# A change to a kernel

A Trainium2 kernel in raw Bass. Each change is traced through the code before it is run; then its result is given, and at the end why.

## The inputs

From the reference program:

~~~python
kernel_name = 'mk_seq_preln_d1_jaxref_r2_9c740d'
~~~

The reference program's inputs, by name, type and shape:

~~~text
L0_attn_x: float32 [8, 1024, 512]
L0_attn_W_DQ: float32 [512, 128]
L0_attn_W_UQ: float32 [128, 512]
L0_attn_W_QR: float32 [128, 256]
L0_attn_W_DKV: float32 [512, 128]
L0_attn_W_UK: float32 [128, 512]
L0_attn_W_UV: float32 [128, 512]
L0_attn_W_KR: float32 [512, 16]
L0_attn_W_O: float32 [512, 512]
L0_ffn_w_gate: float32 [1408, 512]
L0_ffn_w_up: float32 [1408, 512]
L0_ffn_w_down: float32 [512, 1408]
~~~

## The kernel

This version passes the check below. Parts that the changes do not touch are left out, as marked.

~~~python
from contextlib import ExitStack
import numpy as np
import concourse.bass as bass
from concourse import mybir
F32 = mybir.dt.float32
F32R = mybir.dt.float32r
I32 = mybir.dt.int32
U8 = mybir.dt.uint8
ALU = mybir.AluOpType
ACT = mybir.ActivationFunctionType
AX_X = mybir.AxisListType.X
P = 128
# ... lines 13 to 18 left out
NI = 4
GROUPS = HEADS // NI
# ... lines 21 to 36 left out
def own(eng, sem, count):
    eng.wait_ge(sem, count)
# ... lines 39 to 48 left out
def fp4_scales(dve, x, amax, scale, inv, sem, base):
    dve.tensor_reduce(amax, blocks_of(x), AX_X, ALU.max, apply_absolute_value=True).then_inc(sem, 1)
    own(dve, sem, base + 1)
    dve.tensor_scalar(scale, amax, SIXTH * MAGIC, MIN_SCALE * MAGIC, ALU.mult, ALU.max).then_inc(sem, 1)
    own(dve, sem, base + 2)
    dve.reciprocal(inv, scale).then_inc(sem, 1)
    own(dve, sem, base + 3)
# ... lines 56 to 60 left out
def fp4_half_scales(dve, x, amax, scale, inv, sem, base):
    dve.tensor_reduce(amax, blocks_of(x), AX_X, ALU.max, apply_absolute_value=True).then_inc(sem, 1)
    own(dve, sem, base + 1)
    dve.tensor_scalar(scale, amax, SIXTH / 2, MIN_SCALE / 2, ALU.mult, ALU.max).then_inc(sem, 1)
    own(dve, sem, base + 2)
    dve.reciprocal(inv, scale).then_inc(sem, 1)
    own(dve, sem, base + 3)
    dve.tensor_scalar(inv, inv, TIES / CODE_STEP, None, ALU.mult).then_inc(sem, 1)
def fp4_round(dve, y, big, tmp, sem, base):
    bits = big.bitcast(I32)
    dve.tensor_scalar(bits, bits, EXPONENT, TOP_MANTISSA, ALU.bitwise_and, ALU.bitwise_or).then_inc(sem, 1)
    own(dve, sem, base + 1)
    dve.scalar_tensor_tensor(out=tmp, in0=big, scalar=1.5, in1=y, op0=ALU.max, op1=ALU.add).then_inc(sem, 1)
    own(dve, sem, base + 2)
# ... lines 75 to 83 left out
class Front:
    def __init__(self, nc, ctx, t):
        def sb(name, shape, dt=F32):
            return ctx.enter_context(nc.sbuf_tensor("sb_" + name, shape, dt, side="right"))
        def sem(name):
            return ctx.enter_context(nc.semaphore(name))
# ... lines 90 to 121 left out
    def load_raw(self, sp, g):
        for k in range(2):
            sp.dma_start(self.kq_raw[:, k], self.t["kq"][k, bass.ds(g * NI, NI)].rearrange("i p t -> (i p) t")
                         ).then_inc(self.raw_loaded, 16)
    def load_queries(self, sp, g, done, qr):
        sp.dma_start(qr[:].bitcast(F32), self.t["rq"][bass.ds(g * NI, NI)].rearrange("i s f t -> (i s f) t")
# ... lines 128 to 133 left out
def projections(nc, t, B, front):
    with ExitStack() as ctx:
        def sb(name, shape, dt=F32):
            return ctx.enter_context(nc.sbuf_tensor("sb_" + name, shape, dt))
        def sem(name):
            return ctx.enter_context(nc.semaphore(name))
# ... lines 140 to 200 left out
        kq_v = t["kq"].rearrange("k (b m i) p t -> k b (i p) m t", m=GROUPS, i=NI)
# ... lines 202 to 215 left out
        def blocks(eng, body, peeled=1):
# ... lines 217 to 264 left out
            def body(n, b, half, last):
                def load_ahead(u):
                    if not (is_last(b) or half == 1 and isinstance(b, int) and b == B - 2):
                        sp.wait_ge(xin_free, (n + 2) * 2 + u + 1)
                        load_rows(b + 1 + half, 1 - half, u)
                cols = slice(half * BANK, (half + 1) * BANK)
                sp.wait_ge(rope_lo, n * 2 + 2 + 1)
                for s in range(2):
                    for copy in range(2):
                        sp.dma_start(t["kr"][s, b * 2 + copy, :, cols],
                                     kr_out[0:DR, half, s, :]).then_inc(stored[half], 16)
                for k, name in enumerate(("K1", "Q1")):
                    freed(sp, n, name)
                    sp.dma_start(kq_v[k, b, :, :, cols], kq_out[:, half, k]).then_inc(stored[half], 16)
                if not last:
                    sp.wait_ge(piece_ready, n + 1)
                    sp.dma_start(piece_in[:], t["w_all"][n + 1]).then_inc(piece_loaded, 16)
                if last:
                    return
                load_ahead(0)
                freed(sp, n, "V1")
                front.store_values(sp, b, half)
                load_ahead(1)
                sp.wait_ge(piece_done, n + 1)
                front.store_piece(sp, n)
                sp.wait_ge(rope_lo, n * 2 + 2 + 2)
                front.store_rope(sp, b, half)
                load_first_group(b, half)
            blocks(sp, body, 2)
        @block.gpsimd
        def _(pool):
# ... lines 296 to 298 left out
            def inverse_deviation(m):
# ... lines 300 to 303 left out
                own(pool, s_rstd, m * 2 + 2)
# ... lines 305 to 312 left out
            def body(n, b, half, last):
                for k, name in enumerate(("KR", "R")):
                    if name == "KR":
                        a, b_ = turned_kr[:, 0, :], turned_kr[:, 1, :]
                        hi, lo = kr_out[0:DR, half, 0, :], kr_out[0:DR, half, 1, :]
                    else:
                        a, b_ = turned[:, 0], turned[:, 1]
                        hi, lo = r_out[:, half, 0], r_out[:, half, 1]
                    (freed_last if last else freed)(pool, n, name)
                    pool.tensor_tensor(a, a, b_, ALU.add).then_inc(rope_sum, 1)
                    pool.wait_ge(rope_hi, n * 2 + k + 1)
                    pool.tensor_tensor(lo, a, hi, ALU.subtract).then_inc(rope_lo, 1)
                    if name == "KR" and not is_last(b):
                        inverse_deviation(n + 2)
# ... lines 327 to 354 left out
            def body(n, b, half, last):
                units = units_of(last)
                act.wait_ge(stored[half], b * STORES1 + STORES1)
                for name in units:
                    number = unit(n, units.index(name))
                    ps = ring[slot(units, name)]
                    if name[0] == "C":
                        act.wait_ge(ps_ready, number + 1)
                        act.copy(c_hi[:, int(name[1])], ps[:, 0]).then_inc(act_hi, 1)
                    elif name[0] == "X":
                        round_x(int(name[1]), number, slot(units, name))
                    elif name[0] in "KQ" and name != "KR":
                        k, m = "KQ".index(name[0]), int(name[1])
                        act.wait_ge(ps_ready, number + 1)
                        act.copy(kq_out[:, half, k, 2 * m:2 * m + 2, :], ps[:]).then_inc(act_free, 1)
                    elif name[0] == "V":
                        m = int(name[1])
                        act.wait_ge(ps_ready, number + 1)
                        act.copy(v_out[:, half, 2 * m:2 * m + 2, :], ps[:]).then_inc(act_free, 1)
                        if m == 1 and not is_last(b):
                            normalise(n + 2, 1)
                    if name == "Q1" and not is_last(b):
                        normalise(n + 2, 0)
                    if name == ("R" if last else "K1"):
                        act.wait_ge(rope_sum, n * 2 + 1)
                        act.copy(kr_out[0:DR, half, 0, :].bitcast(F32R), turned_kr[:, 0, :]).then_inc(rope_hi, 1)
                    if name == ("K1" if last else "V1"):
                        act.wait_ge(rope_sum, n * 2 + 2)
                        act.copy(r_out[:, half, 0].bitcast(F32R), turned[:, 0]).then_inc(rope_hi, 1)
            blocks(act, body)
        @block.vector
        def _(dve):
# ... lines 387 to 390 left out
            def row_stats(m):
# ... lines 392 to 395 left out
                own(dve, s_stat, m * 10 + 4)
# ... lines 397 to 399 left out
                own(dve, s_stat, m * 10 + 8)
# ... lines 401 to 403 left out
                dve.tensor_scalar(vareps[:], moments[:, :, 1], LN_EPS, None, ALU.add).then_inc(s_stat, 1)
            def rest_of_x(u, where, hi_count, free_count):
# ... lines 406 to 412 left out
                if u == 1:
                    own(dve, dve_free, free_count)
# ... lines 415 to 433 left out
            own(dve, s_wlo, 2)
            row_stats(1)
            y = blocks_of(piece_y[:])
            def quantise_first(n):
# ... lines 438 to 440 left out
                own(dve, piece_scaled, n * SCALES_STEPS + SCALES_STEPS)
# ... lines 442 to 444 left out
            def quantise_rest(n):
                own(dve, piece_ready, n + 1)
                dve.tensor_scalar(piece_big[:], piece_y[:], MAGIC, None, ALU.mult).then_inc(piece_magic, 1)
                own(dve, piece_magic, n + 1)
                fp4_round(dve, piece_y[:], piece_big[:], piece_tmp[:], piece_rounded, n * ROUND_STEPS)
                own(dve, piece_rounded, n * ROUND_STEPS + ROUND_STEPS)
                dve.tensor_tensor(y, y, spread(piece_scale[:], WP // QB), ALU.mult).then_inc(piece_done, 1)
            def body(n, b, half, last):
                units = units_of(last)
                his = [u for u in HI1 if u in units]
                for name in units:
                    number = unit(n, units.index(name))
                    ps = ring[slot(units, name)]
                    if name in HI1:
                        hi_count = n * len(HI1) + (2 + his.index(name) + 1)
                    if name[0] == "C":
                        k = int(name[1])
                        dve.wait_ge(act_hi, hi_count)
                        dve.tensor_tensor(c_lo[:, k], ps[:, 0], c_hi[:, k].bitcast(F32),
                                          ALU.subtract).then_inc(dve_free, 1)
                    elif name == "KR":
                        pos = slice(half * BANK, (half + 1) * BANK)
                        dve.wait_ge(ps_ready, number + 1)
                        dve.wait_ge(rope_lo, n * 2 + 1)
                        dve.tensor_tensor(turned_kr[:, 0, :], ps[0:DR, 0, :], rope[0:DR, 1, pos], ALU.mult)
                        dve.tensor_tensor(turned_kr[:, 1, :], ps[32:32 + DR, 0, :], rope[32:32 + DR, 3, pos],
                                          ALU.mult).then_inc(dve_free, 1)
                    elif name == "R":
                        pos = slice(half * BANK, (half + 1) * BANK)
                        dve.wait_ge(ps_ready, number + 1)
                        dve.wait_ge(rope_lo, n * 2 + 2)
                        dve.tensor_tensor(turned[:, 0], ps[:, 0, :].unsqueeze(1).to_broadcast([P, 2, BANK]),
                                          rope[:, 1:3, pos], ALU.mult)
                        dve.tensor_tensor(turned[:, 1], ps[:, 1, :].unsqueeze(1).to_broadcast([P, 2, BANK]),
                                          rope[:, 0:2, pos], ALU.mult).then_inc(dve_free, 1)
                        if not last:
                            quantise_rest(n)
                    elif name[0] == "X":
                        rest_of_x(int(name[1]), slot(units, name), hi_count,
                                  (n + 1) * len(FREED_BY_DVE) + (FREED_BY_DVE.index("X1") + 1))
                    if name == ("R" if last else "X1"):
                        if not is_last(b):
                            row_stats(n + 2)
                        quantise_first(n)
                        if last:
                            quantise_rest(n)
# ... lines 491 to 493 left out
        def _(pe):
# ... lines 495 to 510 left out
            def body(n, b, half, last):
                units = units_of(last)
                for place, name in enumerate(units):
                    number = unit(n, place)
                    ps = ring[slot(units, name)]
                    if place >= RING1:
                        before = units[place - RING1]
                        (freed_last if last and before in FREED_BY_DVE else freed)(pe, n, before)
                    else:
                        freed(pe, n - 1, UNITS1[place - RING1])
                    if name[0] == "X":
                        transposes(n + 1, int(name[1]), number, slot(units, name))
                        continue
                    xt = [(xt_hi[:, c, :], xt_lo[:, c, :]) for c in range(DC)]
                    ckv, cq = ((c_hi[:, k, :], c_lo[:, k, :]) for k in range(2))
                    if name[0] == "C":
                        if name == "C0":
                            pe.wait_ge(xt_done, n + 1)
                        k = 1 - int(name[1])
                        i = three(ps[:, 0, :], [(w(O_LAT + (2 * c + k) * P), xt[c]) for c in range(DC)])
                    elif name == "KR":
                        pe.wait_ge(s_wlo, 2)
                        i = three(ps[:, 0, :], [(w(O_KR + c * P), xt[c]) for c in range(DC)])
                    elif name[0] in "KQ":
                        if name in ("K0", "Q0") and not (last and name == "Q0"):
                            (freed_last if last else freed)(pe, n, "C0" if name == "K0" else "C1")
                        off, c = (O_UK, ckv) if name[0] == "K" else (O_UQ, cq)
                        for s in range(2):
                            i = three(ps[:, s, :], [(w(off + (2 * int(name[1]) + s) * P), c)])
                    elif name == "R":
                        if last:
                            freed_last(pe, n, "C1")
                        for k in range(2):
                            i = three(ps[:, k, :], [(w(O_QR + k * P), cq)])
                    else:
                        for s in range(2):
                            tok = slice((2 * int(name[1]) + s) * P, (2 * int(name[1]) + s + 1) * P)
                            i = three(ps[:, s, :], [((ckv[0][:, tok], ckv[1][:, tok]),
                                                     (w_hi[:, O_UV:O_QR], w_lo[:, O_UV:O_QR]))])
                    i.then_inc(ps_ready, 1)
            pe.wait_ge(s_wlo, 1)
            blocks(pe, body)
RING2 = 3
PROBS = 6
HALF = S // BANK
STEPS = [(half, j, max(0, P * (j - 4 * half))) for half in range(HALF) for j in range(4 * half + 4)]
NS = len(STEPS)
LOADS2 = 4 * 16
SUMS = [(4, 5), (6, 7)]
# ... lines 560 to 568 stand in the diff
FIRST_LATE = 28
LATE = {28: 7, 29: 8, 30: 9, 31: 10, 32: 2, 33: 1}
def slot_of(n):
    return LATE[n] if n >= FIRST_LATE else n % PREP_SLOTS
def used_in(n):
    return sum(slot_of(m) == slot_of(n) for m in range(n))
CHUNK = 2 * NI * S // P
class Ahead:
    def __init__(self, nc, ctx, t):
        def sb(name, shape, dt=F32):
            return ctx.enter_context(nc.sbuf_tensor("sb_" + name, shape, dt))
        def sem(name):
            return ctx.enter_context(nc.semaphore(name))
        self.ident = sb("ident3", [P, P])
        self.x1 = sb("x1", [P, 4, D])
        self.at_in = sb("at_in", [P, 2, GROUPS, P])
        self.inv_in = sb("inv_in", [P, GROUPS, P])
        self.chunk = sb("chunk", [P, CHUNK])
        self.stage = sb("stage", [P, PREP_SLOTS, D])
        self.wo_hi, self.wo_lo = (sb(f"wo_{x}", [P, GROUPS, D], F32R) for x in ("hi", "lo"))
        self.at_hi, self.at_lo = (sb(f"at_{x}", [P, GROUPS, P], F32R) for x in ("hi", "lo"))
        self.in_loaded = [sem(f"in_loaded{i}") for i in range(2)]
        self.x_loaded = [sem(f"ffn_x_loaded{i}") for i in range(2)]
        self.loads = [sem(f"prep_loaded{i}") for i in range(PREP_SLOTS + LATE_SLOTS)]
        self.pv_done = sem("pv_done")
        self.denoms_done = sem("denoms_done")
        self.ps_od = ctx.enter_context(nc.psum_tensor("ps_od", [P, 2, BANK], F32))
        self.s_id = sem("prep_ident")
        self.s_wo = sem("prep_wo")
        self.s_wo_hi = sem("prep_wo_hi")
        self.s_wo_lo = sem("prep_wo_lo")
        self.inv_loaded = sem("inv_loaded")
        self.at_divided = sem("at_divided")
        self.chunk_loaded = sem("chunk_loaded")
        self.chunk_inverted = sem("chunk_inverted")
        self.chunk_stored = sem("chunk_stored")
        self.at_rounded = sem("at_rounded")
        self.at_rest = sem("at_rest")
        self.at_v = t["at"].rearrange("(b g) p (j q) -> b j p g q", g=GROUPS, q=P)
        self.x_v = t["x"].rearrange("b (j p) d -> b j p d", p=P)
        self.dn, self.dinv = t["dn"], t["dinv"]
        self.inv_v = t["dinv"].rearrange("a p c -> (a p c)").rearrange("(b g i j q) -> b j i g q", g=GROUPS, i=NI, q=P,
                                                                      j=TILES)
        self.mats = [t["wq_all"].rearrange("a b c -> (a b c)")[m * F * D:(m + 1) * F * D]
                     .rearrange("(r c) -> r c", c=(D, D, F)[m]) for m in range(3)]
# ... lines 614 to 623 left out
    def load_inverse(self, sp, b, j):
        b, j = (b + 1, j - TILES) if j >= TILES else (b, j)
        for i in range(NI):
            sp.dma_start(self.inv_in[i * DH:(i + 1) * DH],
                         self.inv_v[b, j, i].unsqueeze(0).to_broadcast([DH, GROUPS, P])).then_inc(self.inv_loaded, 16)
    def divide_tile(self, pool, i, inverses, loads):
        pool.wait_ge(self.in_loaded[i], loads)
        pool.wait_ge(self.inv_loaded, inverses)
        at = self.at_in[:, i]
        pool.tensor_tensor(at, at, self.inv_in[:], ALU.mult).then_inc(self.at_divided, 1)
# ... lines 634 to 640 left out
        m, r, a, w = self.jobs[n]
        sp.dma_start(to[:, 0:w], self.mats[m][r * P:(r + 1) * P, a:a + w]).then_inc(self.loads[slot_of(n)], 16)
def attention(nc, t, B, front, ahead):
    with ExitStack() as ctx:
        def sb(name, shape, dt=F32):
            return ctx.enter_context(nc.sbuf_tensor("sb_" + name, shape, dt))
        def sem(name):
            return ctx.enter_context(nc.semaphore(name))
        scores = [ctx.enter_context(nc.psum_tensor(f"scores{i}", [P, 2, BANK], F32)) for i in range(RING2)]
        ps_o, ps_d = ahead.ps_od[:, 0, :], ahead.ps_od[:, 1, :]
        bound, ones, s_cst = front.bound, front.ones, front.s_cst
        split0 = [sb(f"{x}0", [P, S], F32R) for x in ("k_hi", "k_lo", "q_hi", "q_lo")]
        split1 = [sb(f"{x}1", [P, S], F32R) for x in ("k_hi", "k_lo", "q_hi", "q_lo")]
        low_probs = sb("probs", [P, PROBS - 2, NI, BANK])
        high_probs = front.r_out.rearrange("p h s c t -> p h (s c) t")
        k_hi, k_lo, q_hi, q_lo = ([split0[x], split1[x]] for x in range(4))
        kq_raw = front.kq_raw
        qr = [front.qr, sb("qr1", [P, S], F32R)]
        kr_hi = [front.kr_hi, sb("kr_hi1", [P, S], F32R)]
        kr_lo = [front.kr_lo, sb("kr_lo1", [P, S], F32R)]
        v_sb = [front.v, sb("v1", [P, S // P, P])]
        added = front.v_out
        o_sb = sb("o", [P, HALF, BANK])
        d_sb = sb("d", [P, BANK])
        WP = t["w_all"].shape[-1]
        w_in, w_sb, w_big, w_tmp = front.piece_in, front.piece_y, front.piece_big, front.piece_tmp
        w_amax, w_scale, w_inv = front.piece_amax, front.piece_scale, front.piece_inv
        w_loaded = sem("w_loaded2")
        w_scaled = sem("w_scaled")
        w_y = sem("w_y")
        w_magic = sem("w_magic")
        w_rounded = sem("w_rounded")
        w_done = sem("w_done")
        w_stored = sem("w_stored2")
        raw_loaded = front.raw_loaded
        raw_rounded = sem("raw_rounded")
        raw_split = sem("raw_split")
        loaded = front.loaded
        half_stored = STORES1 * (B + 1)
        sc_ready = sem("sc_ready")
        sc_free = sem("sc_free")
        clipped = sem("clipped")
        summed = sem("summed")
        pv_done = ahead.pv_done
        denoms_done = ahead.denoms_done
# ... lines 686 to 691 stand in the diff
        G2 = 2 * B
        def probs(k):
            k = k % PROBS
            return low_probs[:, k] if k < PROBS - 2 else high_probs[:, k - (PROBS - 2)]
        def groups(eng, body):
            body(0, 0, True, False)
            body(0, 1, False, False)
            if G2 > 2:
                with eng.Fori(1, G2 - 1, 1) as it2:
                    body(it2, 0, False, False)
                    body(it2, 1, False, False)
            body(G2 - 1, 0, False, False)
            body(G2 - 1, 1, False, True)
        def following(it2, s):
            return (it2, 1) if s == 0 else (it2 + 1, 0)
        def preceding(it2, s):
            return (it2, 0) if s == 1 else (it2 - 1, 1)
        def step_no(it2, s, k):
            return it2 * (2 * NS) + (s * NS + k)
        def half_no(it2, s, half):
            return it2 * 4 + (2 * s + half)
        def sums(it2, s, n):
            return it2 * (4 * len(SUMS)) + (s * len(SUMS) + n) * 2
        def denom_no(it2, s, n):
            return it2 * (2 * len(DENOMS)) + (s * len(DENOMS) + n)
        def totals(it2, s):
            return it2 * 4 + s * 2
        block = ctx.enter_context(nc.Block())
        @block.sync
        def _(sp):
            def load_raw(it2, s):
                g = it2 * 2 + s
                sp.wait_ge(raw_split, g * 2 + 2)
                front.load_raw(sp, g)
            def load(it2, s):
                g = it2 * 2 + s
                for hl, kr in enumerate((kr_hi, kr_lo)):
                    front.load_key(sp, hl, it2, loaded[s], kr[s])
                front.load_values(sp, g, loaded[s], v_sb[s])
                front.load_queries(sp, g, loaded[s], qr[s])
            def load_piece(it2):
                sp.dma_start(w_in[:], t["w_all"][2 * B + it2]).then_inc(w_loaded, 16)
            def store_piece(it2):
                sp.wait_ge(w_done, it2 + 1)
                sp.dma_start(t["wq_all"][2 * B + it2], w_sb[:]).then_inc(w_stored, 16)
            def store(it2, s, half):
# ... lines 738 to 746 left out
            load_raw(0, 1)
            load_piece(0)
            for h in range(HALF):
                sp.wait_ge(front.stored[h], half_stored)
            load(0, 1)
            def body(it2, s, first, last):
                if not first:
                    store(*preceding(it2, s), 1)
                    if not last:
                        sp.wait_ge(pv_done, step_no(it2, s, 0) + PROBS)
                        load(*following(it2, s))
                if s == 1 and not (isinstance(it2, int) and it2 == 0):
                    sp.wait_ge(ahead.chunk_stored, it2 * 16 + 16)
                    for h in range(HALF):
                        sp.wait_ge(d_stored[h], it2 * 32 + 16)
                    ahead.load_chunk(sp, it2 - 1)
                if not (isinstance(it2, int) and it2 == G2 - 1):
                    load_raw(it2 + 1, s)
                if last:
                    sp.dma_start(ahead.ident[:], t["ident"]).then_inc(ahead.s_id, 16)
                    sp.dma_start(ahead.x1[:], t["W_O"].rearrange("(c p) n -> p c n", p=P)).then_inc(ahead.s_wo, 16)
                    for h in range(HALF):
                        sp.wait_ge(at_stored[h], 16 * (GROUPS + 1))
                    ahead.load_tile(sp, 0, 0)
                    sp.wait_ge(ahead.chunk_stored, 4 * 16)
                    ahead.load_inverse(sp, 0, 0)
                    ahead.load_tile(sp, 0, 1)
                    for n in range(PREP_SLOTS):
                        ahead.load_job(sp, n, ahead.stage[:, n])
                    sp.wait_ge(ahead.at_divided, 1)
                    ahead.load_inverse(sp, 0, 1)
                store(it2, s, 0)
                if s == 1 and not (isinstance(it2, int) and it2 == 0):
                    sp.wait_ge(ahead.chunk_inverted, it2)
                    ahead.store_chunk(sp, it2 - 1)
                if s == 0:
                    if not (isinstance(it2, int) and it2 == G2 - 1):
                        sp.wait_ge(w_y, it2 + 1)
                        load_piece(it2 + 1)
                else:
                    store_piece(it2)
            groups(sp, body)
            sp.wait_ge(w_stored, 16 * (G2 + 1))
            for h in range(HALF):
                sp.wait_ge(at_stored[h], 16 * (2 * G2 + 1 - h))
                sp.wait_ge(d_stored[h], 16 * (2 * G2 + 1 - h))
# ... lines 793 to 799 stand in the diff
            act.sem_inc(o_free, 1)
            act.sem_inc(d_free, 1)
            act.sem_inc(ahead.chunk_stored, 32)
            def round_raw(it2, s, k):
                act.wait_ge(raw_loaded, it2 * 64 + (s * 32 + 32))
                act.copy((k_hi, q_hi)[k][s][:], kq_raw[:, k]).then_inc(raw_rounded, 1)
            for h in range(HALF):
                act.sem_inc(at_stored[h], 16)
                act.sem_inc(d_stored[h], 16)
            act.sem_inc(w_stored, 16)
            def exponentials(it2, s, k, first, between=None):
                number = step_no(it2, s, k)
                off = STEPS[k][2]
                if first and PROBS - 2 <= k < PROBS:
                    act.wait_ge(front.stored[k - (PROBS - 2)], half_stored)
                act.wait_ge(pv_done, number + 1)
                if k >= PROBS and k - PROBS in DENOMS:
                    act.wait_ge(denoms_done, denom_no(it2, s, DENOMS.index(k - PROBS) + 1))
                if k < PROBS and k - PROBS + NS in DENOMS and not first:
                    act.wait_ge(denoms_done, denom_no(*preceding(it2, s), DENOMS.index(k - PROBS + NS) + 1))
                for n, x in enumerate(SUMS):
                    if k - PROBS in x:
# ... lines 822 to 827 stand in the diff
                                   scores[(2 * k + pair) % RING2][:, :, off:BANK], ACT.Exp,
                                   scale=SCALE).then_inc(sc_free, 1)
                    if pair == 0 and between is not None:
                        copy_out(*between)
            def copy_denominators(it2, s, half):
                act.wait_ge(denoms_done, denom_no(it2, s, len(DENOMS) if half else DENOMS_HALF))
                act.wait_ge(d_stored[1 - half], it2 * 32 + (s * 16 + 16 + 16 * half))
                act.copy(d_sb[:], ps_d).then_inc(d_free, 1)
            def copy_out(it2, s, half):
                act.wait_ge(pv_done, step_no(it2, s, NS if half else 4) + PROBS)
                act.wait_ge(at_stored[half], it2 * 32 + (s * 16 + 16))
                act.copy(o_sb[:, half, :], ps_o).then_inc(o_free, 1)
            round_raw(0, 0, 0)
            round_raw(0, 0, 1)
            exponentials(0, 0, 0, True)
            def body(it2, s, first, last):
                for k in range(NS):
                    between = None
                    if k == 0 and not first:
                        between = (*preceding(it2, s), 1)
                    if k == 4:
                        between = (it2, s, 0)
                    if k + 1 < NS:
                        exponentials(it2, s, k + 1, first, between)
                    elif not last:
                        exponentials(*following(it2, s), 0, False)
                    if k == 0 and not first:
                        copy_denominators(*preceding(it2, s), 1)
                    if k == DENOM_STEP:
                        copy_denominators(it2, s, 0)
                    if k in (1, 2) and not last:
                        round_raw(*following(it2, s), k - 1)
                    if k == 2 and s == 1:
                        act.wait_ge(w_y, it2 + 1)
                        act.mul(w_big[:], w_sb[:], MAGIC).then_inc(w_magic, 1)
                    if last and 7 <= k < 7 + GROUPS:
                        if k == 7:
                            act.wait_ge(ahead.s_wo, 16)
                        act.copy(ahead.wo_hi[:, k - 7], ahead.x1[:, k - 7]).then_inc(ahead.s_wo_hi, 1)
                    if last and k == 9:
                        act.wait_ge(ahead.at_divided, 1)
                        act.copy(ahead.at_hi[:], ahead.at_in[:, 0]).then_inc(ahead.at_rounded, 1)
            groups(act, body)
        @block.vector
        def _(dve):
            dve.wait_ge(s_cst, 3)
            def clip(it2, s, k):
                number = step_no(it2, s, k)
                half, j, off = STEPS[k]
                dve.wait_ge(sc_free, number * 2 + (2 + RING2))
                if j >= 4 * half:
                    pr = probs(k)[:, :, off:off + P]
                    i = dve.scalar_tensor_tensor(out=pr, in0=pr, scalar=P_MIN,
                                                 in1=bound[:].unsqueeze(1).to_broadcast([P, NI, P]),
# ... lines 882 to 885 left out
                if off_rest < BANK:
                    pr = probs(k)[:, :, off_rest:BANK]
                    i = dve.tensor_scalar(pr, pr, P_MAX, P_MIN, ALU.min, ALU.max)
                i.then_inc(clipped, 1)
            def add_up(it2, s, n, pair, first):
                a, b = SUMS[n]
                own(dve, clipped, step_no(it2, s, b) + 1)
                if not first:
                    dve.wait_ge(denoms_done, denom_no(it2, s, 0))
                heads = slice(2 * pair, 2 * pair + 2)
                dve.tensor_tensor(added[:, n, heads], probs(a)[:, heads], probs(b)[:, heads],
                                  ALU.add).then_inc(summed, 1)
            def add_sums(it2, s, pair):
                own(dve, summed, sums(it2, s, 1) + (pair + 1))
                heads = slice(2 * pair, 2 * pair + 2)
                dve.tensor_tensor(added[:, 0, heads], added[:, 0, heads], added[:, 1, heads], ALU.add).then_inc(total, 1)
# ... lines 902 to 913 left out
            def body(it2, s, first, last):
# ... lines 915 to 918 left out
                for k in range(NS):
                    if k + 1 < NS:
# ... lines 921 to 933 left out
                    elif k == 1 and s == 0:
                        own(dve, w_scaled, scaled + 1)
                        dve.tensor_scalar(w_scale[:], w_amax[:], SIXTH * MAGIC, MIN_SCALE * MAGIC, ALU.mult,
                                          ALU.max).then_inc(w_scaled, 1)
                    elif k == 4 and s == 1:
                        if not last:
                            rest_of_raw(*following(it2, s), 1)
                        own(dve, w_rounded, rounded + 1)
                        dve.scalar_tensor_tensor(out=w_tmp[:], in0=w_big[:], scalar=1.5, in1=w_sb[:], op0=ALU.max,
                                                 op1=ALU.add).then_inc(w_rounded, 1)
                    elif k == 2 and s == 0:
                        own(dve, w_scaled, scaled + 2)
                        dve.reciprocal(w_inv[:], w_scale[:]).then_inc(w_scaled, 1)
                    elif k == 10 and s == 1:
                        add_sums(it2, s, 1)
                        own(dve, w_rounded, rounded + 2)
                        dve.scalar_tensor_tensor(out=w_sb[:], in0=w_big[:], scalar=1.5, in1=w_tmp[:], op0=ALU.max,
                                                 op1=ALU.subtract, reverse1=True).then_inc(w_rounded, 1)
                    elif k == 3:
                        if not last:
                            rest_of_raw(*following(it2, s), 0)
                        own(dve, w_scaled, scaled + 3)
# ... lines 956 to 959 left out
                    elif k == 5:
                        add_up(it2, s, 0, 0, first)
                    elif k == 6:
                        add_up(it2, s, 0, 1, first)
                    elif k == 7:
                        add_up(it2, s, 1, 0, first)
                    elif k == 8:
                        add_up(it2, s, 1, 1, first)
# ... lines 968 to 974 left out
                    elif k == 11 and s == 0:
                        own(dve, w_scaled, scaled + 4)
                        if first:
                            dve.wait_ge(front.piece_stored, 16 * (2 * B + 1))
                        dve.wait_ge(w_stored, it2 * 16 + 16)
                        dve.tensor_tensor(w, blocks_of(w_in[:]), spread(w_inv[:], WP // QB), ALU.mult).then_inc(w_y, 1)
                    elif k == 11:
                        own(dve, w_rounded, rounded + 3)
                        dve.tensor_tensor(w, w, spread(w_scale[:], WP // QB), ALU.mult).then_inc(w_done, 1)
                    if last and k >= NS - GROUPS:
                        rest_of_wo(k - (NS - GROUPS))
            groups(dve, body)
        @block.tensor
        def _(pe):
            pe.sem_inc(pv_done, PROBS)
            pe.wait_ge(s_cst, 3)
            for n in range(WARM_UP):
                pe.matmul(ps_d[0:DH, 0:DH], ones[:], bound[:, 0:DH], start=True, stop=True)
            def score(it2, s, k):
                number = step_no(it2, s, k)
                half, j, off = STEPS[k]
                if k == 0:
                    pe.wait_ge(loaded[s], it2 * LOADS2 + LOADS2)
                    pe.wait_ge(raw_split, it2 * 4 + (s * 2 + 2 + 2))
                keys = slice(j * P, (j + 1) * P)
                queries = slice(half * BANK + off, (half + 1) * BANK)
                rounds = [(k_hi, q_hi), (k_lo, q_hi), (k_hi, q_lo), (kr_hi, qr), (kr_lo, qr)]
                pe.wait_ge(sc_free, number * 2 + 2)
                for n, (key, query) in enumerate(rounds):
                    for i in range(NI):
                        rows = slice(DH * i, DH * i + DH)
                        mm = pe.matmul(scores[(2 * k + i // 2) % RING2][:, i % 2, off:BANK], key[s][rows, keys],
                                       query[s][rows, queries], start=(n == 0), stop=(n == len(rounds) - 1))
                        if n == len(rounds) - 1 and i % 2 == 1:
                            mm.then_inc(sc_ready, 1)
            def weigh(it2, s, k):
                number = step_no(it2, s, k)
                half, j, off = STEPS[k]
                pe.wait_ge(clipped, number + 1)
                if j == 0:
                    pe.wait_ge(o_free, half_no(it2, s, half) + 1)
                last = j == 4 * half + 3
                for i in range(NI):
                    rows = slice(DH * i, DH * i + DH)
                    mm = pe.matmul(ps_o[rows, off:BANK], v_sb[s][:, j, rows], probs(k)[:, i, off:BANK],
                                   start=(j == 0), stop=last)
                mm.then_inc(pv_done, 1)
            def denominators(it2, s, k):
# ... lines 1023 to 1029 stand in the diff
                    src, off = probs(k), STEPS[k][2]
                start = n in (0, DENOMS_HALF)
                if start:
                    pe.wait_ge(d_free, half_no(it2, s, half) + 1)
                for i in range(NI):
                    mm = pe.matmul(ps_d[DH * i:DH * i + DH, off:BANK], ones[:], src[:, i, off:BANK], start=start,
                                   stop=n in (DENOMS_HALF - 1, len(DENOMS) - 1))
                mm.then_inc(denoms_done, 1)
            score(0, 0, 0)
            def body(it2, s, first, last):
                for k in range(NS):
                    if k + 1 < NS:
                        score(it2, s, k + 1)
                    elif not last:
                        score(*following(it2, s), 0)
                    if k > 0:
                        weigh(it2, s, k - 1)
                    elif not first:
                        weigh(*preceding(it2, s), NS - 1)
                        for x in DENOMS_NEXT:
                            denominators(*preceding(it2, s), x)
                    for x in DENOMS_AT.get(k, ()):
                        denominators(it2, s, x)
            groups(pe, body)
            weigh(G2 - 1, 1, NS - 1)
            for x in DENOMS_NEXT:
                denominators(G2 - 1, 1, x)
RING3 = 4
UNITS3 = ["WO", "HT0", "G0", "HT1", "G1", "G2", "XT", "DN"]
UNITS3_BEFORE = ["WO", "XT"]
UNITS3_FIRST = [u for u in UNITS3 if u not in ("HT0", "HT1", "DN")]
UNITS3_LAST = [u for u in UNITS3 if u not in ("WO", "XT")]
UNITS3_AFTER = ["HT0", "HT1", "DN"]
TILES = S // P
UNROLL3 = 4
PREP_SLOTS = 7
GATE_JOBS = 2 * FC
SLICES = [(0, 512), (512, 1024), (1024, F)]
HT_CHUNKS = [(0, 8), (8, FC)]
X_STEPS = SCALES_STEPS + 1 + ROUND_STEPS
def feed_forward(nc, t, B, ahead):
    with ExitStack() as ctx:
        def sb(name, shape, dt=F32):
            return ctx.enter_context(nc.sbuf_tensor("sb_" + name, shape, dt))
        def sem(name):
            return ctx.enter_context(nc.semaphore(name))
# ... lines 1076 to 1113 left out
        all_weighed = PROBS + B * GROUPS * NS
        all_denoms = B * GROUPS * len(DENOMS)
# ... lines 1116 to 1184 left out
        last_dn = t["dn"].rearrange("a p c -> (a p c)").rearrange("(g i q) -> g i q", i=NI, q=S)[B * GROUPS - 1, :, BANK:S]
# ... lines 1186 to 1259 left out
            def body(b, j):
                q, r = b * HALF + j // UNROLL3, j % UNROLL3
                if exists(q, r + 2):
                    sp.wait_ge(stored[(r + 2) % 4], count(q, (r + 2) // 4 * 4, 4, 16))
                    ahead.load_x(sp, b, j + 2)
                if exists(q, r + 3):
                    sp.wait_ge(ps_free, number(q, r, "WO") + RING3 + 1)
                    ahead.load_tile(sp, b, j + 3)
                if exists(q, r + 1):
                    store_x_scale(q, r + 1)
                    spread_x_scale(q, r + 1)
                for s in range(2):
                    spread_h_scale(q, r, s)
                if exists(q, r + 3):
                    sp.wait_ge(ahead.at_divided, count(q, r, 1, 3))
                    ahead.load_inverse(sp, b, j + 3)
                spread_h_scale(q, r, 2)
                if exists(q, r - 1):
                    store(b, j - 1)
                if isinstance(b, int) and (b, j) == (0, 1):
                    sp.wait_ge(ahead.chunk_inverted, 2 * B)
                    ahead.store_chunk(sp, 2 * B - 1)
                if isinstance(b, int) and (b, j) == (0, 2):
                    sp.wait_ge(ahead.chunk_stored, 16 * (2 * B + 2))
# ... lines 1284 to 1296 left out
        def _(pool):
# ... lines 1298 to 1305 left out
            def divide(q, r):
                ahead.divide_tile(pool, r % 2, count(q, r, 16 * NI, 16 * NI), count(q, r // 2 * 2, 8, 16))
# ... lines 1308 to 1310 left out
            def inverse_deviation(q, r):
# ... lines 1312 to 1315 left out
                own(pool, s_rstd, count(q, r, 3, 3))
# ... lines 1317 to 1325 left out
            def body(q, r):
                if exists(q, r + 1):
                    inverse_deviation(q, r + 1)
                hidden_y(q, r, 0)
                if exists(q, r + 2):
                    divide(q, r + 2)
                if flags(q, r)[0]:
                    pool.wait_ge(ps_ready, number(q, r, "G1") + 1)
                    pool.memset(h_codes[2], CONSTANT_BYTES).then_inc(constants, 1)
                hidden_y(q, r, 1)
                hidden_y(q, r, 2)
                if exists(q, r + 2):
                    rest_of_attention(q, r + 2)
            iterations(pool, body)
        @block.scalar
        def _(act):
# ... lines 1342 to 1406 left out
            def body(q, r):
                first = flags(q, r)[0]
# ... lines 1409 to 1413 left out
                if first:
# ... lines 1415 to 1418 left out
                if first:
# ... lines 1420 to 1424 left out
                if first:
# ... lines 1426 to 1430 left out
                if following and not first:
# ... lines 1432 to 1442 left out
                if first:
# ... lines 1444 to 1449 left out
        def _(dve):
# ... lines 1451 to 1454 left out
            def residual(q, r, it):
# ... lines 1456 to 1458 left out
                dve.tensor_tensor(x, ps[:, 0, :], x, ALU.add).then_inc(ps_free, 1)
                own(dve, ps_free, number(*it, "WO") + RING3 + 1)
                dve.bn_stats(stats[:], x).then_inc(ln_steps, 1)
                own(dve, ln_steps, count(q, r, 3, 1))
                dve.sem_inc(stats_seen, 1)
                dve.bn_aggr(moments[:], stats[:]).then_inc(ln_steps, 1)
                own(dve, ln_steps, count(q, r, 3, 2))
                dve.tensor_scalar(vareps[:], moments[:, 1:2], LN_EPS, None, ALU.add).then_inc(ln_steps, 1)
            def x_to_y(q, r):
# ... lines 1468 to 1470 left out
                own(dve, x_chain, n + SCALES_STEPS)
# ... lines 1472 to 1487 left out
            def hidden(q, r, s):
# ... lines 1489 to 1492 left out
                own(dve, ps_free, number(q, r, f"G{s}") + RING3 + 1)
# ... lines 1494 to 1519 left out
            def result(q, r):
                ps = read_out(q, r + 1, "DN")
                x = x1[:, r % 4, :]
                dve.tensor_tensor(x, ps[:, 0, :], x, ALU.add).then_inc(ps_free, 1)
# ... lines 1524 to 1540 left out
            def body(q, r):
                following = exists(q, r + 1)
                first = flags(q, r)[0]
# ... lines 1544 to 1547 left out
                if first:
# ... lines 1549 to 1554 left out
                if first:
# ... lines 1556 to 1560 left out
                if first:
# ... lines 1562 to 1565 left out
                if first:
# ... lines 1567 to 1581 left out
                if first:
# ... lines 1583 to 1664 left out
            def body(q, r):
                following = exists(q, r + 1)
                if following:
                    project(q, r + 1, (q, r))
                for s in range(3):
                    if s < 2 and exists(q, r - 1):
                        turn_hidden(q, r, s)
                    gate_up(q, r, s)
                if following:
                    turn_x(q, r + 1, (q, r))
                if exists(q, r - 1):
                    down(q, r - 1)
# ... lines 1677 to 1719 left out
~~~

## The check

Each version is built for the chip and then run in the instruction-level simulator with its race detector on. The run must end, and the outputs must be finite and agree with the reference within bounds. A version can fail by a data race, a semaphore race, a deadlock, NaN or inf, wrong values, a read of memory that it has not written, or a refusal by the build. The simulator fills memory that was never written with NaN and refuses most reads of bytes that still belong to an earlier tile.

## Change 1, to the kernel above

~~~diff
--- before.py
+++ after.py
@@ -560,9 +560,10 @@
 TOTAL_STEP = NS - 1
 WARM_UP = 32
 TOTAL = "total"
-DENOMS = [0, 1, 2, 3, 8, 9, 10, 11, TOTAL]
-DENOMS_AT = {3: [0], 4: [1], 5: [2], 6: [3], 9: [8], 11: [9]}
-DENOMS_NEXT = [10, 11, TOTAL]
+DENOMS = [0, 1, 2, 3, TOTAL, 9, 10, 11]
+DENOMS_AT = {3: [0], 4: [1], 5: [2], 6: [3]}
+FIFTH = 8
+DENOMS_NEXT = [TOTAL, 9, 10, 11]
 DENOMS_HALF = 4
 DENOM_STEP = 6
 LATE_SLOTS = 4
@@ -686,6 +687,9 @@
         o_free = sem("o_free")
         d_free = sem("d_free")
         total = sem("total")
+        fifth_added = sem("fifth_added")
+        sums_seen = sem("sums_seen")
+        passed = sb("passed", [P, 1])
         at_stored = [sem(f"at_stored{h}") for h in range(HALF)]
         d_stored = [sem(f"d_stored{h}") for h in range(HALF)]
         dn_v = t["dn"].rearrange("a p c -> (a p c)").rearrange("(g i q) -> g i q", i=NI, q=S)
@@ -793,7 +797,17 @@
             sp.wait_ge(ahead.chunk_stored, 16 * (G2 + 1))
         @block.gpsimd
         def _(pool):
-            ahead.divide_tile(pool, 0, 16 * NI, 16)
+            pool.memset(passed[:], 0.0).then_inc(sums_seen, 1)
+            pool.wait_ge(sums_seen, 1)
+            def body(it2, s, first, last):
+                if last:
+                    ahead.divide_tile(pool, 0, 16 * NI, 16)
+                pool.wait_ge(clipped, step_no(it2, s, FIFTH) + 1)
+                pool.wait_ge(total, totals(it2, s) + 2)
+                own(pool, sums_seen, it2 * 2 + (s + 1))
+                pool.tensor_tensor(passed[:], passed[:], passed[:], ALU.add).then_inc(sums_seen, 1)
+                pool.dma_start(added[:, 0], probs(FIFTH), accum_op=ALU.add).then_inc(fifth_added, 16)
+            groups(pool, body)
         @block.scalar
         def _(act):
             act.sem_inc(sc_free, RING2)
@@ -822,6 +836,9 @@
                         act.wait_ge(summed, sums(it2, s, n + 1))
                     if k - PROBS + NS in x and not first:
                         act.wait_ge(summed, sums(*preceding(it2, s), n + 1))
+                if k - PROBS + NS == FIFTH and not first:
+                    before = preceding(it2, s)
+                    act.wait_ge(fifth_added, before[0] * 32 + (before[1] * 16 + 16))
                 for pair in range(2):
                     act.wait_ge(sc_ready, number * 2 + (pair + 1))
                     act.activation(probs(k)[:, 2 * pair:2 * pair + 2, off:BANK],
@@ -1023,7 +1040,7 @@
                 n = DENOMS.index(k)
                 half = int(n >= DENOMS_HALF)
                 if k == TOTAL:
-                    pe.wait_ge(total, totals(it2, s) + 2)
+                    pe.wait_ge(fifth_added, it2 * 32 + (s * 16 + 16))
                     src, off = added[:, 0], 0
                 else:
                     pe.wait_ge(clipped, step_no(it2, s, k) + 1)
~~~

### Trace

1. The diff in order.
 - Constants: `DENOMS` goes from nine entries to eight, `[0,1,2,3,TOTAL,9,10,11]`. `DENOMS_AT` loses 8 and 9, `FIFTH = 8` appears, and `DENOMS_NEXT` becomes `[TOTAL,9,10,11]`.
 - Attention setup: semaphores `fifth_added` and `sums_seen`, buffer `passed` [128,1] fp32.
 - Pool: a memset, then a loop over groups with `divide_tile` in the last group, an add on `passed`, and an accumulating DMA of `probs(8)` into `added[:, 0]`.
 - ACT: a wait on `fifth_added` before slot 2 is reused.
 - PE: TOTAL waits on `fifth_added` instead of `total`.

2. Is step 8 full width? `STEPS` has k=0..3 for half 0 and k=4..11 for half 1 with j=0..7. Offsets for k=4..8 are 0; k=9,10,11 have 128, 256, 384. `exponentials` writes `probs(8)[..., 0:512]`, and the diagonal block goes through the clip with `bound`. All 512 columns are defined, so adding them to the 4..7 total is arithmetically the same denominator. The half 1 set is 4+5+6+7+8 plus 9, 10, 11, with nothing lost or doubled.

3. PSUM flags. `start = n in (0, DENOMS_HALF)`: n=4 is now TOTAL, with `src, off = added[:, 0], 0`. The opening matmul covers columns 0..511, then 9, 10 and 11 accumulate in narrower ranges. `stop` falls at n=3 and n=7. The half is `int(n >= 4)`, so TOTAL waits for `d_free` of half 1, given by the half 0 copy at k=6. The Trainium skill's PSUM page has the first matmul clear the bits of its bank and quadrants; every head's first matmul here opens its own 32-row quadrant, so no other head is damaged.

4. Does the issue order match the indices? PE issues 0,1,2,3 at k=3..6, then in the next body at k=0, after `weigh(..., 11)`, TOTAL,9,10,11. That is indices 0..7. `denom_no` steps by 8 per group and 16 per it2. The half 0 copy waits for base+4, the half 1 copy for base+8. `all_denoms` uses `len(DENOMS)` and follows. Counts agree.

5. Slot reuse, slots being k mod 6.
 - k=6..9 wait for denominators 0..3 of this group; k=10, 11 wait for `summed` of 4 and 5.
 - The next group's k=0, 1 wait for sums of 6 and 7, and k=3, 4, 5 wait for indices 5, 6, 7 (entries 9, 10, 11).
 - The next group's k=2 has 2-6+12=8, which left `DENOMS`. The new line waits for `fifth_added` at `before[0]*32 + before[1]*16 + 16`. For group (1,0) the predecessor is (0,1), giving 32, which is two DMAs. For (0,1) it is 16. The DMA's read is over before ACT overwrites slot 2, and `pv_done` covers PE's weigh read.

6. DMA inputs. Pool waits `clipped >= step_no(...,8)+1`, so the exp and clip of step 8 are finished. It waits `total >= totals+2`; `add_sums` increments once per pair, so the threshold covers both halves of `added[:, 0]`. For (0,0) that is 2, for (0,1) 4, for (1,0) 6. No DVE write of `added[:, 0]` comes between that and TOTAL.

7. Could the next `add_up(…, 0, …)` at k=5 collide with the DMA or with TOTAL's read? It waits `denoms_done >= denom_no(it2, s, 0)`, all eight denominators of the previous group. TOTAL among them waited for the full `fifth_added`. DMA write, PE read and DVE write are in a chain.

8. Could two accumulating DMAs share `fifth_added` in flight? The DMA skill page warns that increments of overlapping DMAs on one semaphore can fill each other's count. DMA g+1 needs total(g+1), which needs `add_up` g+1, which by step 7 needs DMA g complete. ACT's wait for g precedes its exp of step 8 in g+1, needed by DMA g+1 through `clipped`. Each threshold is met by its own increments.

9. Legality. Source and destination are fp32 in SBUF, both [128,4,512], with 2048 contiguous elements per partition. The same page permits accumulation only from GpSimd, which this is. Destination elements are named once. Pool add and memset are on SBUF. `passed` adds 4 bytes per partition before any padding; the total cannot be formed.

10. `passed` and `sums_seen`. The memset raises it to 1; group 0 waits 1 and raises to 2; (0,1) waits 2; (1,0) waits 3. The threshold `it2*2+s+1` matches. The data stays 0+0. Nobody waits for the last add by semaphore before `feed_forward` may reuse those bytes; only the end of the block stands there. Likewise the memset follows the end of the projections block, as do ACT's first writes into `split0`. The printed lines do not show what block exit emits, so some doubt stays on this tiny buffer.

11. Deadlock, middle trip. PE at the next k=0 waits for `fifth_added`, which needs total from DVE k=10 and clipped 8. DVE's k=10 needs clips through 11, fed by ACT and PE score work already issued before PE reaches the wait. ACT's `copy_denominators(preceding,1)` follows exp 1; PE's score 1 is issued before TOTAL. No path leads back to PE.

12. Deadlock, last trip. Pool runs `divide_tile` before its final DMA. It needs SP's tile and inverse loads, which come after `store(preceding, 1)` and the preceding stores. Those need the previous group's DMA, already issued by Pool. ACT waits `at_divided` at k=9, after issuing exp 10. None of the divide's inputs needs the final DMA. After the divide, Pool's final DMA feeds the trailing TOTAL, and PE consumes it before leaving. The chain is open-ended, not a cycle.

13. Weighing. The riskiest access is the accumulating DMA on `added[:, 0]` and `probs(8)`. It is closed by `pool.wait_ge(total, totals(it2, s) + 2)` in front, by TOTAL's `fifth_added` wait behind, and by the new ACT wait for slot 2. What remains is block-boundary ordering of `passed` and SBUF room, neither indicated as failing. The forecast is a pass.

Verdict before the run: it passes the check (chance of passing: 82 in 100).

### Result

The version passed the check.

## Why change 1 passed

A near version deadlocked:

~~~text
DeadlockException: Deadlock detected!
simulate(): machine quiescent with 28 timeline(s) still parked — deadlock:
  core 0 I-1924: parked on SemWait { wait: SyncWait { sync_type: semaphore, id: 157, ant_name: Some("at_divided"), wait_mode: sem_ge_imm, wait_value: Some(1), wait_reg: None }, receive_overhead_ns: 0 }
  core 0 I-1998: parked on SemWait { wait: SyncWait { sync_type: semaphore, id: 178, ant_name: Some("total"), wait_mode: sem_ge_imm, wait_value: Some(64), wait_reg: None }, receive_overhead_ns: 8 }
[cut]
~~~

From that version to this one:

~~~diff
--- before.py
+++ after.py
@@ -801,4 +801,6 @@
             pool.wait_ge(sums_seen, 1)
             def body(it2, s, first, last):
+                if last:
+                    ahead.divide_tile(pool, 0, 16 * NI, 16)
                 pool.wait_ge(clipped, step_no(it2, s, FIFTH) + 1)
                 pool.wait_ge(total, totals(it2, s) + 2)
@@ -807,5 +809,4 @@
                 pool.dma_start(added[:, 0], probs(FIFTH), accum_op=ALU.add).then_inc(fifth_added, 16)
             groups(pool, body)
-            ahead.divide_tile(pool, 0, 16 * NI, 16)
         @block.scalar
         def _(act):
~~~

The order in Pool's last group is where it could most easily have broken. ACT's last body issues `exponentials(it2, s, k + 1, ...)`, then at k=9 runs `act.wait_ge(ahead.at_divided, 1)`. The exponential of step 11 is issued only at k=10, behind that wait. DVE raises the last `total` in `add_sums(it2, s, 1)` at k=10, after the clip of step 11, which waits on `sc_free` from that exponential.

So the final `total` needs `at_divided`. The version holds because `if last: ahead.divide_tile(...)` stands before `pool.wait_ge(total, ...)`. The divide needs only SP's tile and inverse loads. They follow `store(*preceding(it2, s), 1)`, whose denominators need the previous group's DMA, not the final one.

The near version had the divide after `groups(pool, body)`. Its message shows waits on `at_divided` for 1 and `total` for 64. For it2=15, s=1, `totals + 2` is 60+2+2 = 64, so the second wait is Pool's in the last group. The first is ACT's or SP's, since SP also waits for `at_divided` 1. The rule is in-order issue on each engine's queue against cross-engine waits. It comes from the code and is confirmed by the message.

On a chip. No chip run of this version is shown, and a pass in the simulator leaves that open.

The trace in hindsight. The forecast was right. Step 12 decided it: it found the divide placed ahead of the final DMA and free of any need for it. It stopped short of the opposite dependency, that the exponential of step 11 sits behind ACT's `at_divided` wait and feeds Pool's last `total`, which is why the placement is required. Steps 6 and 11 rest partly on left-out lines: the call of `add_sums` for pair 0 and the calls of `clip`. The pass settles, for the simulator, the doubts of steps 9 and 10 about SBUF room and about `passed` at block boundaries.

To carry over. When a queue gains waits inside a loop, check every existing instruction left after the loop: find which engine waits for it, and whether that engine's later work feeds the loop's final wait.
